# A change to a kernel

A Trainium2 kernel in raw Bass. Each change is traced through the code before it is run; then its result is given, and at the end why.

## The inputs

From the reference program:

~~~python
kernel_name = 'mk_adaln_ffn_d2_seqx_r4_0a4ad8'
~~~

The reference program's inputs, by name, type and shape:

~~~text
x: float32 [32, 64, 1024]
itok_B_0_15: int32 [32]
itok_B_2_6: int32 [32]
L0_cond_weights: float32 [16, 64, 64]
L0_ffn_W_base: float32 [1024, 1024]
L0_ffn_b_base: float32 [1024]
L0_ffn_enc0: float32 [32, 1024]
L0_ffn_enc1: float32 [8, 1024]
L0_ffn_coefs0: float32 [3, 1024, 32]
L0_ffn_coefs1: float32 [3, 1024, 8]
L0_ffn_mask0: bool [3, 1024, 32]
L0_ffn_mask1: bool [3, 1024, 8]
L1_cond_W_gate: float32 [2752, 1024]
L1_cond_W_up: float32 [2752, 1024]
L1_cond_W_down: float32 [1024, 2752]
L1_cond_A_gate: float32 [1, 16, 16, 1024]
L1_cond_B_gate: float32 [1, 16, 2752, 16]
L1_cond_A_up: float32 [1, 16, 16, 1024]
L1_cond_B_up: float32 [1, 16, 2752, 16]
L1_cond_A_down: float32 [1, 16, 16, 2752]
L1_cond_B_down: float32 [1, 16, 1024, 16]
L1_ffn_weight: float32 [1024, 1024]
L1_ffn_bias: float32 [1024]
~~~

## The kernel

This version passes the check below. Parts that the changes do not touch are left out, as marked.

~~~python
from contextlib import ExitStack
import concourse.bass as bass
from concourse import mybir
F32 = mybir.dt.float32
F32R = mybir.dt.float32r
U8 = mybir.dt.uint8
ALU = mybir.AluOpType
ACT = mybir.ActivationFunctionType
P = 128
H = 1024
KC = H // P
F = 2752
PT = 3
NQ = F // (P * PT)
TILES = NQ * PT
# ... lines 16 to 22 left out
RANK = 16
# ... lines 24 to 26 left out
NAT_SLOTS = 3
NAT_X, NAT_W, NAT_REM, NAT_FIRST, NAT_SIGN, NAT_GU = 0, 4, 12, (13, 14, 17), 15, 15
NAT_UNITS = 57
SPLIT_SLOTS = 3
SPLIT_X, SPLIT_W, SPLIT_AG, SPLIT_AU, SPLIT_REM, SPLIT_GU, SPLIT_BD = 0, 4, 12, 13, 14, 15, 57
SPLIT_UNITS = 60
# ... lines 33 to 39 stand in the diff
PART_PIECES = len(PART)
PIECES = len(HEAD) + (NQ - 1) * PART_PIECES + len(LAST)
LOW_PIECES = PIECES - 2 * KC
PART_LOWS = PART_PIECES - 2
assert PIECES % 2 == 0 and PART_PIECES % 2 == 0
def first_of(name):
    return HEAD.index(name) if name in HEAD else len(HEAD) + (PART if name in PART else LAST).index(name)
def lows_before(c):
    return sum(not x.startswith("S") for x in (HEAD + PART)[:max(0, c)])
ACTS = TILES + 1
START = 1
# ... lines 51 to 54 left out
STAGE = 2 + KC
DOWNS = STAGE * NQ
DOWN_BANKS = (3, 4, 5, 3, 4, 5, 3, 4, 5, 3)
LAST_BANKS = (3, 4, 5, 0, 1, 2, 3, 4, 5, 3)
ADDED = STAGE
# ... lines 60 to 62 left out
def build_layers(nc, x, cond_index, lora_index, cond_w, W_base, b_base, enc0, enc1, coefs, masks, fourier, scratch,
                 W_gate, W_up, W_down, A_gate, B_gate, A_up, B_up, A_down, B_down, sign_w, bias, identity,
                 own_batch, out):
    with ExitStack() as ctx:
        def sb(name, shape, dtype):
            return ctx.enter_context(nc.sbuf_tensor(name, shape, dtype))
        def sem(name):
            return ctx.enter_context(nc.semaphore(name))
        with ExitStack() as early:
            def early_sb(name, shape, dtype=F32):
                return early.enter_context(nc.sbuf_tensor(name, shape, dtype))[:]
# ... lines 74 to 83 left out
        with ExitStack() as late:
            late.enter_context(nc.sbuf_tensor("below_out", [P, 2 * KC * G + 7168], F32))
# ... lines 86 to 88 left out
        lora_b = sb("lora_b", [P, 3, PT, 2, P], F32R)
# ... lines 90 to 106 left out
        nat_b = sb("nat_b", [P, 2, 4, 2, PT * RANK], F32)
# ... lines 108 to 118 left out
        ps = ctx.enter_context(nc.psum_tensor("ps", [P, 8, 512], F32))
        ident_in, const_in, const_set = sem("ident_in"), sem("const_in"), sem("const_set")
        coef_in, enc_in = sem("coef_in"), sem("enc_in")
        table_in = [sem(f"table_in{i}") for i in range(4)]
        base_in = [sem(f"base_in{i}") for i in range(BASE_SLOTS)]
        kept_step, wsum_done, g_psum, g_read = sem("kept_step"), sem("wsum_done"), sem("g_psum"), sem("g_read")
        base_turned, w_psum, w_added = sem("base_turned"), sem("w_psum"), sem("w_added")
        w_stored = [sem(f"w_stored{u}") for u in range(KC)]
        nat_full = [sem(f"nat_full{i}") for i in range(NAT_SLOTS)]
        nat_c_full = [sem(f"nat_c_full{p}") for p in range(4)]
        nat_down_full, nat_b_full = sem("nat_down_full"), sem("nat_b_full")
        nat_a_full = [sem("nat_a_full0"), sem("nat_a_full1")]
        nat_b_rem_full, nat_ad_full, nat_sign_full = sem("nat_b_rem_full"), sem("nat_ad_full"), sem("nat_sign_full")
        pool_passed = sem("pool_passed")
        plain_hi, plain_lo = sem("plain_hi"), sem("plain_lo")
        piece_turned, piece_hi, piece_lo = sem("piece_turned"), sem("piece_hi"), sem("piece_lo")
        mix_hi, mix_lo = sem("mix_hi"), sem("mix_lo")
        mixed_psum, mixed_hi, mixed_lo = sem("mixed_psum"), sem("mixed_hi"), sem("mixed_lo")
        xt_copied = sem("xt_copied")
        x1_psum, x1_sum, x1_hi, x1_lo = sem("x1_psum"), sem("x1_sum"), sem("x1_hi"), sem("x1_lo")
# ... lines 139 to 145 stand in the diff
        down_psum, down_added = sem("down_psum"), sem("down_added")
        down_hi, down_lo = sem("down_hi"), sem("down_lo")
        out_psum, out_read = sem("out_psum"), sem("out_read")
        out_sum, out_turned = sem("out_sum"), sem("out_turned")
        out_stored = [sem("out_stored0"), sem("out_stored1")]
        block = ctx.enter_context(nc.Block())
        def nat_filled(g, q, n):
            return (NAT_UNITS // NAT_SLOTS * g + PART_UNITS // NAT_SLOTS * q + (n // NAT_SLOTS + 1)) * 128
        def piece_number(g, q, c):
            return PIECES * g + PART_PIECES * q + c
# ... lines 156 to 158 left out
        def _(sp):
            def constants():
                sp.dma_start(own_sb[:], own_batch).then_inc(const_in, 16)
# ... lines 162 to 167 left out
            def load_base(u):
                if u >= BASE_SLOTS:
                    sp.wait_ge(base_turned, u - BASE_SLOTS + 1)
                for hq in range(4):
                    sp.dma_start(base[32 * hq:32 * hq + 32, u % BASE_SLOTS], base_rows[u, hq])\
                      .then_inc(base_in[u % BASE_SLOTS], 16)
            x_rows = x.rearrange("(n p) c -> n p c", p=P)
            part_rows = [a[0:FB, :].rearrange("(q fq ff j) (hq c) -> q ff fq j hq c", q=NQ, fq=4, j=PT, hq=4)
                         for a in (W_gate, W_up)]
            rest_rows = [a[FB:F, :].rearrange("(fq ff) (hq c) -> hq ff fq c", fq=2, hq=4) for a in (W_gate, W_up)]
            sign_rows = sign_w.rearrange("(b u o) (hq c) -> u hq o b c", u=KC, b=4, hq=4)
            down_rows = W_down[:, 0:FB].rearrange("(b h) (q fq c) -> q fq h b c", h=32, q=NQ, fq=4)
            down_rest = W_down[:, FB:F].rearrange("(b h) (fq c) -> fq h b c", h=32, fq=2)
            before = {NAT_W + u + 3: ("plain", 4 + u) for u in range(KC)}
            before |= {NAT_X + 3 + p: ("plain", p) for p in range(4)}
            before |= {NAT_REM + 3: ("piece", "REM")}
            before |= {NAT_FIRST[0] + 3: ("piece", "G0"), NAT_FIRST[1] + 3: ("piece", "U0")}
            def free_nat(g, q, n):
                if n >= NAT_GU + 3:
                    name = ("nextB", "nextU0", "nextG1", "U1", "G2", "U2")[n - NAT_GU - 3]
                    c = first_of(name) + (3 if name == "nextB" else 2)
                    if n < NAT_GU + 6:
                        c -= PART_PIECES
                    sp.wait_ge(piece_turned, piece_number(g, q, c))
                elif n >= 3:
                    kind, what = before[n]
                    if kind == "plain":
                        sp.wait_ge(plain_lo, 12 * g + what + 1)
                    else:
                        sp.wait_ge(piece_turned, piece_number(g, 0, first_of(what) + 2))
            def nat_quadrant(hq, n):
                return nat[32 * hq:32 * hq + 32, n % NAT_SLOTS, :].rearrange("p (b c) -> p b c", b=4)
            def load_gate_up(g, q, n, part, k):
                free_nat(g, q, n)
                for hq in range(4):
                    src = part_rows[k % 2][bass.ds(part, 1), :, :, k // 2, hq, :].rearrange("a f b c -> (a f) b c")
                    sp.dma_start(nat_quadrant(hq, n), src).then_inc(nat_full[n % NAT_SLOTS], 32)
            def load_down(part):
                for fq in range(4):
                    sp.dma_start(nat_down[32 * fq:32 * fq + 32],
                                 down_rows[bass.ds(part, 1), fq].rearrange("a h b c -> (a h) b c"))\
                      .then_inc(nat_down_full, 16)
            def load_sign(g, i):
                n = NAT_SIGN + i
                free_nat(g, 0, n)
                for hq in range(4):
                    sp.dma_start(nat_quadrant(hq, n), sign_rows[6 + i, hq]).then_inc(nat_full[n % NAT_SLOTS], 32)
            def load_sign_part(g, q):
                sp.wait_ge(piece_turned, piece_number(g, q - 1, first_of("Sq") + 2))
                for hq in range(4):
                    sp.dma_start(nat_a[32 * hq:32 * hq + 32, 1],
                                 sign_rows[bass.ds(q, 1), hq].rearrange("a o b c -> (a o) b c"))\
                      .then_inc(nat_sign_full, 16)
            out_rows = out.rearrange("(g n t) (hq a c) -> g hq a t n c", g=NG, t=32, hq=4, a=2)
            def load_x(g, p, ahead=None):
# ... lines 223 to 225 left out
                elif ahead is not None:
                    sp.wait_ge(piece_turned, piece_number(ahead, NQ - 1, first_of(("U1", "G2", "U2")[p]) + 2))
                sp.dma_start(nat[:, n % NAT_SLOTS, :], x_rows[bass.ds(4 * g + p, 1)].rearrange("a p c -> (a p) c"))\
                  .then_inc(nat_full[n % NAT_SLOTS], 128)
            def load_weight(g, u):
                n = NAT_W + u
                free_nat(g, 0, n)
                sp.wait_ge(w_stored[u], 16)
                sp.dma_start(nat[:, n % NAT_SLOTS, :], scratch[u]).then_inc(nat_full[n % NAT_SLOTS], 128)
            def store(g):
                for half in range(2):
                    sp.wait_ge(out_turned, START + 8 * g + 4 * half + 4)
                    for hq in range(4):
                        sp.dma_start(out_rows[bass.ds(g, 1), hq, half].rearrange("a t n c -> (a t) n c"),
                                     out_halves[half][32 * hq:32 * hq + 32]).then_inc(out_stored[half], 16)
            def load_down_rest(g):
                sp.wait_ge(piece_turned, piece_number(g, NQ - 1, first_of("D2") + 2))
                for quadrant in range(4):
                    sp.dma_start(nat_down[32 * quadrant:32 * quadrant + 32, :, 0:32], down_rest[quadrant % 2])\
                      .then_inc(nat_down_full, 16)
            def group(g):
                free_nat(g, 0, NAT_REM)
                for t in range(2):
                    for hq in range(4):
                        sp.dma_start(nat_quadrant(hq, NAT_REM)[:, 2 * t:2 * t + 2, :], rest_rows[t][hq])\
                          .then_inc(nat_full[NAT_REM % NAT_SLOTS], 16)
                for k in range(2):
                    load_gate_up(g, 0, NAT_FIRST[k], 0, k)
                sp.wait_ge(out_stored[1], 64 * (START + g))
                load_down(0)
                for i in range(2):
                    load_sign(g, i)
                load_gate_up(g, 0, NAT_FIRST[2], 0, 2)
                with sp.Fori(0, NQ - 1) as q:
                    load_sign_part(g, q)
                    for k in range(3, 6):
                        load_gate_up(g, q, NAT_GU + k, q, k)
                    for k in range(2):
                        load_gate_up(g, q, NAT_GU + PART_UNITS + k, q + 1, k)
                    sp.wait_ge(piece_turned, piece_number(g, q, first_of("D2") + 2))
                    load_down(q + 1)
                    load_gate_up(g, q, NAT_GU + PART_UNITS + 2, q + 1, 2)
                for k in range(3, 6):
                    load_gate_up(g, NQ - 1, NAT_GU + k, NQ - 1, k)
            sp.dma_start(act_f[:, 0:P], identity).then_inc(ident_in, 16)
            for p in range(3):
                load_x(0, p)
            for i in range(2):
                sp.dma_start(coef[i], coefs[i].rearrange("e (p c) r -> p e (c r)", c=KC)).then_inc(coef_in, 16)
                sp.dma_start(coef_mask[i], masks[i].rearrange("e (p c) r -> p e (c r)", c=KC)).then_inc(coef_in, 16)
            load_x(0, 3)
            table_rows = fourier.rearrange("(p c) n -> p c n", c=KC)
            for i in range(4):
                sp.dma_start(table[:, 2 * i:2 * i + 2], table_rows[:, 2 * i:2 * i + 2]).then_inc(table_in[i], 16)
            sp.dma_start(enc[0:R0, :], enc0).then_inc(enc_in, 16)
            sp.dma_start(enc[R0:RL, :], enc1).then_inc(enc_in, 16)
            for u in range(BASE_SLOTS):
                load_base(u)
            for semaphore in out_stored:
                sp.sem_inc(semaphore, 64 * START)
# ... lines 286 to 288 left out
            sp.wait_ge(plain_lo, 4)
            for slot in range(NAT_SLOTS):
                sp.sem_inc(nat_full[slot], 128 * sum(n % NAT_SLOTS == slot for n in range(NAT_W, NAT_W + KC)))
# ... lines 292 to 305 left out
            for s in range(2):
                sp.wait_ge(out_stored[s], 64 * (START + NG))
        @block.gpsimd
        def _(pool):
# ... lines 310 to 346 left out
            def load_b(index, part):
                for b, i in enumerate(index):
                    for t in range(2):
                        pool.dma_start(nat_b[32 * (b // 2):32 * (b // 2) + 32, t, :, b % 2, :],
                                       b_rows[t][bass.ds(part, 1), bass.ds(i, 1)].rearrange("q a f b c -> (q a f) b c"))\
                            .then_inc(nat_b_full, 16)
# ... lines 353 to 357 left out
            def wait_turned(g, q, name, pieces):
                wait(piece_turned, piece_number(g, q, first_of(name) + pieces))
            def group(g):
# ... lines 361 to 368 left out
                wait_turned(g, 0, "ADREM", 1)
                load_ad(index, 0)
                with pool.Fori(0, NQ - 1) as q:
                    wait_turned(g, q - 1, "nextB", 3)
# ... lines 373 to 386 left out
        HALVES = ((slice(0, P // 2), slice(0, G // 2)), (slice(P // 2, P), slice(G // 2, G)))
        def rest_columns(kind):
            return lora_b_rem[:, kind].rearrange("p t (n f) -> p (t n) f", n=2)[:, 0::3, :]
        def bank_of(c):
            return ps[:, T_BANK + c % 2, :]
# ... lines 392 to 403 left out
        def _(act):
            def copy(dst, src):
                return act.activation(dst, src, ACT.Copy)
            def slot_read(g, q, m):
                if m < 3:
                    act.wait_ge(down_psum, START + DOWNS * g)
                elif m < SPLIT_W + 3:
                    act.wait_ge(mixed_psum, START + 8 * g + 2 * (m - 3) + 2)
                elif m < SPLIT_AG + 3:
                    act.wait_ge(x1_psum, 8 * g + m - 3 - SPLIT_W + 1)
# ... lines 414 to 420 stand in the diff
            def plain_unit(g, i, n, m):
                act.wait_ge(nat_full[n % NAT_SLOTS], nat_filled(g, 0, n))
                slot_read(g, 0, m)
                copy(*tiled(i, split[:, m % SPLIT_SLOTS, 0, :], nat[:, n % NAT_SLOTS, :])).then_inc(plain_hi, 1)
            def piece(g, q, c, dst, src, func=ACT.Copy):
                act.wait_ge(piece_turned, piece_number(g, q, c) + 1)
                act.activation(dst, src, func).then_inc(piece_hi, 1)
            def doubled(g, q, c, dsts, src):
                act.wait_ge(piece_turned, piece_number(g, q, c) + 1)
                for dst, (rows, _) in zip(dsts, HALVES):
                    for to, _ in HALVES:
                        last = copy(dst[to], src[rows])
                last.then_inc(piece_hi, 1)
            def unit(g, q, name, m):
                c = first_of(name)
                slot_read(g, q, m)
                for half in range(2):
                    piece(g, q, c + half, split[:, m % SPLIT_SLOTS, 0, 512 * half:512 * half + 512], bank_of(c + half))
            def sign_unit(g, q, name, u):
                c = first_of(name)
                for half in range(2):
                    piece(g, q, c + half, sign_target(u, half),
                          bank_of(c + half).rearrange("p (m o) -> p m o", m=4), ACT.Sign)
            def down_tile(g, q, j):
                c = first_of(f"D{j}")
                act.wait_ge(down_psum, START + DOWNS * g + STAGE * q)
# ... lines 447 to 456 stand in the diff
                act.wait_ge(nat_c_full[p], 32 * (g + 1))
                act.wait_ge(mixed_psum, START + 8 * g + max(0, 2 * p - 2))
                copy(mix[:, p % 2, 0, :], nat_c[:, p, :]).then_inc(mix_hi, 1)
            def mixing(g, e):
                p, kh = e // 2, e % 2
                b0, b1 = S1_BANKS[e % 3]
                src = ps[:, b0:b1, :].rearrange("p a (k n t) -> p (a k) n t", k=2, n=2)
# ... lines 464 to 466 left out
            def x1_tile(g, u):
                act.wait_ge(x1_sum, 8 * g + u + 1)
                copy(x1[:, 0, u, :], acc[:, u, :]).then_inc(x1_hi, 1)
            def rank(g, n):
                act.wait_ge(rank_sum, 3 * g + n + 1)
                for rows, tokens in HALVES:
# ... lines 473 to 483 left out
            def act_rest(g):
                act.wait_ge(up_read, START + ACTS * g)
                act.wait_ge(rest_psum, g + 1)
                for (_, tokens), (other, _) in zip(HALVES, HALVES[::-1]):
                    last = act.activation(gated[other, tokens], ps[0:64, 2, tokens], ACT.Silu)
                last.then_inc(gate_read, 1)
                act.wait_ge(rank_lo, START + 3 * g + 2)
                copy(act_f[0:64, 256:512], ps[64:128, 2, 256:512]).then_inc(rest_moved, 1)
                act.wait_ge(up_read, START + ACTS * g + 1)
                for (_, tokens), (other, _) in zip(HALVES, HALVES[::-1]):
                    last = copy(rest_in[other, 0, tokens], act_f[other, tokens])
                last.then_inc(act_hi, 1)
            def act_tile(g, q, j):
                act.wait_ge(up_read, START + ACTS * g + PT * q + j + 1)
                act.wait_ge(gate_psum, TILES * g + PT * q + j + 1)
                act.activation(gated[:], ps[:, 2 * j % 3, :], ACT.Silu).then_inc(gate_read, 1)
                act.wait_ge(up_read, START + ACTS * g + PT * q + j + 2)
                copy(acts[:, 0, j, :], act_f[:]).then_inc(act_hi, 1)
            def last_weights(g, q, name, slot_of):
                c = first_of(name)
                for half in range(2):
                    cols = slice(512 * half, 512 * half + 512)
                    act.wait_ge(piece_turned, piece_number(g, q, c + half) + 1)
# ... lines 507 to 509 left out
            def part(g, q, last):
# ... lines 511 to 531 left out
                lora_b_tiles(g, q, "nextB", q + 1)
# ... lines 533 to 539 left out
            def weight_unit(g, u):
                plain_unit(g, 4 + u, NAT_W + u, SPLIT_W + u)
# ... lines 542 to 545 left out
            def mixing_all(g, weights):
                for e in range(8):
# ... lines 548 to 553 left out
                    if weights and e in (3, 5, 7):
                        weight_unit(g, e // 2 - 1)
            def store_weight(u):
                act.wait_ge(w_added, 2 * u + 2)
                act.dma_start(scratch[u], base_t[:, u]).then_inc(w_stored[u], 16)
            def first_layer_all(g, making):
                for u in range(KC):
                    x1_tile(g, u)
                    if making and u < 4:
                        store_weight(u + 4)
                    if u < 5:
                        if making:
# ... lines 566 to 577 stand in the diff
                act.wait_ge(out_psum, START + 8 * g)
                doubled(g, 0, c, [rest_columns(kind) for kind in range(2)],
                        bank_of(c)[:, 0:P].rearrange("p (t f) -> p t f", t=2))
            def group(g, last):
                act.wait_ge(x1_psum, 8 * g + KC)
                act.wait_ge(out_stored[0], 64 * (START + g))
                rank(g, 0)
# ... lines 585 to 599 stand in the diff
                down_ranks(g)
                for m in range(KC):
                    if m == 1:
                        act.wait_ge(down_psum, START + DOWNS * (g + 1))
                    act.wait_ge(down_added, ADDED + DOWNS * (g + 1) - KC + m + 1)
                    copy(down(0, m), acc[:, m, :]).then_inc(down_hi, 1)
# ... lines 606 to 622 left out
        def _(dve):
            def lo(dst, full, hi):
                return dve.tensor_tensor(dst, full, hi.bitcast(F32), ALU.subtract)
            def plain_unit(g, i, n, m):
                s = m % SPLIT_SLOTS
                dve.wait_ge(plain_hi, 12 * g + i + 1)
                lo(*tiled(i, split[:, s, 1, :], nat[:, n % NAT_SLOTS, :], split[:, s, 0, :])).then_inc(plain_lo, 1)
            def turn(g, q, c, dst, src):
                if c < 2:
                    dve.wait_ge(piece_lo, START + LOW_PIECES * g)
                else:
                    dve.wait_ge(piece_hi, piece_number(g, q, c - 1))
                    dve.wait_ge(piece_lo, START + low_number(g, q, c - 1))
                dve.transpose(dst, src).then_inc(piece_turned, 1)
            def piece_low(g, q, c, dst, src, hi):
                dve.wait_ge(piece_hi, piece_number(g, q, c) + 1)
                lo(dst, src, hi).then_inc(piece_lo, 1)
            def doubled_low(g, q, c, kinds, src):
                dve.wait_ge(piece_hi, piece_number(g, q, c) + 1)
                for kind, (rows, _) in enumerate(HALVES):
                    last = lo(kinds[2][rows], src[rows], kinds[kind][rows])
                last.then_inc(piece_lo, 1)
# ... lines 645 to 653 left out
            def weight_unit(g, q, name, n, m):
                dve.wait_ge(nat_full[n % NAT_SLOTS], nat_filled(g, q, n))
                c = first_of(name)
                turn_unit(g, q, c, nat[:, n % NAT_SLOTS, :])
                unit_lows(g, q, c, m)
# ... lines 659 to 663 left out
            def last_lows(g, q, name, slot_of):
                c = first_of(name)
                for half in range(2):
                    cols = slice(512 * half, 512 * half + 512)
                    dve.wait_ge(piece_hi, piece_number(g, q, c + half) + 1)
# ... lines 669 to 672 left out
            def b_down_unit(g, q):
                dve.wait_ge(nat_a_full[0], 128 * (2 * g + 2))
                c = first_of("BD")
                rows = nat_a[:, 0].rearrange("p a c -> p (a c)").rearrange("p (q m s r) -> p m q r s", q=4, m=KC, s=2)
                for half in range(2):
                    if c + half >= 2:
                        dve.wait_ge(piece_hi, piece_number(g, q, c + half - 1))
# ... lines 680 to 684 left out
                    t.then_inc(piece_turned, 1)
# ... lines 686 to 690 left out
            def sign_part(g, q):
                dve.wait_ge(nat_sign_full, 64 * ((NQ - 1) * g + q + 1))
                turn_unit(g, q, first_of("Sq"), nat_a[:, 1].rearrange("p b c -> p (b c)"))
            def down_tile(g, q, j):
                c = first_of(f"D{j}")
                dve.wait_ge(nat_down_full, 64 * (8 * g + q + 1))
                rows = nat_down[:].rearrange("p (q m) (f j) -> p m q f j", q=4, j=PT)
# ... lines 698 to 704 left out
            def down_rest(g, q):
                c = first_of("DREM")
                dve.wait_ge(nat_down_full, 64 * (8 * g + 8))
                rows = nat_down[:, :, 0:32].rearrange("p (q m) f -> p m q f", q=4)
                for half in range(2):
                    turn(g, q, c + half, bank_of(c + half).rearrange("p (m q h) -> p m q h", m=4, q=4),
                         rows[:, 4 * half:4 * half + 4])
            def a_down_rest(g):
                c = first_of("ADREM")
                dve.wait_ge(nat_ad_full, 128 * (9 * g + 2))
                turn(g, 0, c, bank_of(c)[:, 0:P].rearrange("p (b a) -> p b a", b=4), nat_ad[:, :, 0:32])
                dve.wait_ge(piece_hi, piece_number(g, 0, c) + 1)
                for i, ((_, _), (other, _)) in enumerate(zip(HALVES, HALVES[::-1])):
                    last = lo(ad_rest[other, 1 - i, :], bank_of(c)[other, 64 * i:64 * i + 64], ad_rest[other, i, :])
                last.then_inc(piece_lo, 1)
            def a_down_tiles(g, q):
                c = first_of("AD")
                dve.wait_ge(nat_ad_full, 128 * (9 * g + q + 3))
                turn(g, q, c, bank_of(c)[:, 0:PT * P].rearrange("p (j b a) -> p j b a", j=PT, b=4),
# ... lines 724 to 741 stand in the diff
                turn(g, 0, c, bank_of(c)[:, 0:P].rearrange("p (n r s) -> p n r s", n=4, r=RANK),
                     nat_b_rem[:].rearrange("p t fq s r -> p (t fq) r s"))
                doubled_low(g, 0, c, [rest_columns(kind) for kind in range(3)],
                            bank_of(c)[:, 0:P].rearrange("p (t f) -> p t f", t=2))
            def cond(g, p):
                dve.wait_ge(mix_hi, 4 * g + p + 1)
                lo(mix[:, p % 2, 2, :], nat_c[:, p, :], mix[:, p % 2, 0, :]).then_inc(mix_lo, 1)
            def mixing(g, e):
                p, kh = e // 2, e % 2
                b0, b1 = S1_BANKS[e % 3]
                src = ps[:, b0:b1, :].rearrange("p a (k n t) -> p (a k) n t", k=2, n=2)[:, :, 0, :]
# ... lines 753 to 755 left out
            def x1_total(g, u):
                dve.wait_ge(x1_psum, 8 * g + u + 1)
                dve.wait_ge(xt_copied, 8 * g + 8)
                dve.scalar_tensor_tensor(out=acc[:, u, :], in0=ps[:, X1_BANKS[u], :], scalar=b_col[:, u:u + 1],
                                         in1=acc[:, u, :], op0=ALU.add, op1=ALU.add).then_inc(x1_sum, 1)
# ... lines 761 to 763 left out
            def rank(g, n):
# ... lines 765 to 767 left out
                dve.wait_ge(act_lo, START + ACTS * g)
# ... lines 769 to 774 left out
            def down_columns(g):
                dve.wait_ge(down_added, ADDED + DOWNS * (g + 1) - KC)
                dve.wait_ge(act_lo, START + ACTS * (g + 1))
                dve.tensor_tensor(act_f[:].rearrange("p (h t) -> p h t", h=2), acc[:, KC:, 0:256], acc[:, KC:, 256:512],
                                  ALU.add).then_inc(ranks_added, 1)
            def down_ranks(g):
                dve.wait_ge(ranks_moved, g + 1)
                for rows, tokens in HALVES:
                    last = dve.tensor_tensor(act_f[rows, tokens], act_f[rows, tokens], gated[rows, tokens], ALU.add)
                last.then_inc(ranks_whole, 1)
                dve.wait_ge(ranks_whole, g + 1)
                for i, (rows, tokens) in enumerate(HALVES):
                    t = act_f[rows, tokens].rearrange("p (b s) -> p b s", b=4)
                    last = dve.tensor_tensor(t, t, own_sb[rows, 4 * i:4 * i + 4].unsqueeze(2).to_broadcast([64, 4, S]),
# ... lines 789 to 794 left out
            def act_rest(g):
                dve.wait_ge(gate_read, ACTS * g + 1)
                dve.wait_ge(rest_moved, g + 1)
                dve.tensor_tensor(act_f[64:128, 0:256], ps[64:128, 2, 0:256], gated[64:128, 0:256], ALU.mult)
                dve.tensor_tensor(act_f[0:64, 256:512], gated[0:64, 256:512], act_f[0:64, 256:512], ALU.mult)\
                   .then_inc(up_read, 1)
                dve.wait_ge(act_hi, ACTS * g + 1)
                for (_, tokens), (other, _) in zip(HALVES, HALVES[::-1]):
                    last = lo(rest_in[other, 1, tokens], act_f[other, tokens], rest_in[other, 0, tokens])
                last.then_inc(act_lo, 1)
            def act_tile(g, q, j):
                n = ACTS * g + PT * q + j + 1
                dve.wait_ge(up_psum, START + TILES * g + PT * q + j + 1)
                dve.wait_ge(gate_read, n + 1)
                dve.wait_ge(act_lo, START + n)
                dve.tensor_tensor(act_f[:], ps[:, (2 * j + 1) % 3, :], gated[:], ALU.mult).then_inc(up_read, 1)
                dve.wait_ge(act_hi, n + 1)
                lo(acts[:, 1, j, :], act_f[:], acts[:, 0, j, :]).then_inc(act_lo, 1)
            def down_first(g, i):
                if i == 0:
                    dve.wait_ge(x1_lo, 8 * g + KC)
                dve.wait_ge(down_psum, START + DOWNS * g + i + 1)
                dve.tensor_copy(acc[:, i, :], ps[:, DOWN_BANKS[i], :]).then_inc(down_added, 1)
            def down_add(g, q, i):
                n = DOWNS * g + STAGE * q + i + 1
                dve.wait_ge(down_psum, START + n)
                dve.wait_ge(down_added, ADDED + n - STAGE)
                dve.tensor_tensor(acc[:, i, :], ps[:, DOWN_BANKS[i], :], acc[:, i, :], ALU.add).then_inc(down_added, 1)
            def down_add_last(g, i):
                row = (KC + i) % STAGE
                dve.wait_ge(down_psum, START + DOWNS * (g + 1) - STAGE + i + 1)
                dve.wait_ge(down_added, ADDED + DOWNS * (g + 1) - STAGE)
                dve.tensor_tensor(acc[:, row, :], ps[:, LAST_BANKS[i], :], acc[:, row, :], ALU.add)\
                   .then_inc(down_added, 1)
# ... lines 829 to 831 left out
            def part(g, q, last, add=down_add):
# ... lines 833 to 858 left out
                lora_b_tiles(g, q, "nextB", q + 1)
# ... lines 860 to 884 left out
            def made_unit(u):
                s = (SPLIT_W + u) % SPLIT_SLOTS
                dve.wait_ge(plain_hi, 4 + u + 1)
                lo(split[:, s, 1, :], base_t[:, u], split[:, s, 0, :]).then_inc(plain_lo, 1)
# ... lines 889 to 918 left out
            def add_weight(u):
                dve.wait_ge(base_turned, u + 1)
                for half in range(2):
                    part_t = base_t[:, u, 512 * half:512 * half + 512]
                    dve.wait_ge(w_psum, 2 * u + half + 1)
                    dve.tensor_tensor(part_t, ps[:, weight_bank(u, half), :], part_t, ALU.add).then_inc(w_added, 1)
            def low_rank_rows(e):
# ... lines 926 to 935 left out
                dve.tensor_copy(near, ps[0:RL, 6, :]).then_inc(g_read, 1)
                dve.wait_ge(g_read, 2)
                dve.tensor_tensor(far, near, ps[0:RL, 7, :], ALU.subtract).then_inc(g_read, 1)
                dve.wait_ge(g_read, 3)
                dve.tensor_tensor(near, ps[0:RL, 7, :], near, ALU.add).then_inc(g_read, 1)
# ... lines 941 to 952 left out
                for u in range(5, KC):
                    turn_base(u)
            def first_layer_all(g, making):
                for u in range(KC):
                    x1_total(g, u)
# ... lines 958 to 968 stand in the diff
                        adapter_unit(g, "AG", 0, SPLIT_AG)
                    elif u == 6:
                        adapter_unit(g, "AU", 1, SPLIT_AU)
                    else:
                        weight_unit(g, 0, "REM", NAT_REM, SPLIT_REM)
                    x1_low(g, u)
                lora_b_rest(g)
            def group(g, last):
                rank(g, 0)
# ... lines 978 to 989 stand in the diff
                part(g, NQ - 1, True)
                for m in range(1, KC):
                    down_low(g, m)
                if not last:
                    mixing_ahead(g + 1)
                for half in range(2):
                    dve.wait_ge(out_stored[half], 64 * (START + g))
                    if half:
                        dve.wait_ge(piece_turned, piece_number(g, NQ - 1, first_of("DREM") + 2))
# ... lines 999 to 1009 left out
            for semaphore in (piece_lo, mix_lo, up_read, out_read, out_sum, out_turned, rank_lo, act_lo):
                dve.sem_inc(semaphore, START)
            dve.sem_inc(down_added, ADDED)
# ... lines 1013 to 1021 left out
        def _(pe):
# ... lines 1023 to 1028 left out
            def mixing(g, e, before):
                p, kh = e // 2, e % 2
                if kh == 0:
                    pe.wait_ge(plain_lo, 12 * g + p + 1)
# ... lines 1033 to 1048 left out
            def first_layer(g, u, half=None):
                m = SPLIT_W + u
                pe.wait_ge(plain_lo, 12 * g + 4 + u + 1)
                if half == 0:
                    pe.wait_ge(mixed_lo, 8 * g + 4)
                if u >= 5:
                    pe.wait_ge(x1_sum, 8 * g + u - 2)
# ... lines 1056 to 1064 left out
            def adapter_product(dst, kinds, n, last):
                for kind, (_, tokens) in enumerate(HALVES):
                    pe.matmul(dst[:, tokens], kinds[kind], lora_t[:, n, 1, tokens], start=False, stop=False)
                return pe.matmul(dst, kinds[2], lora_t[:, n, 0, :], start=False, stop=last)
            def wait_unit(g, q, name):
                pe.wait_ge(piece_lo, START + low_number(g, q, first_of(name) + 2))
            def of_x1(dst, m, last, wait=lambda k: None):
                for k in range(KC):
                    wait(k)
                    mm = product(dst, stationary(m, k), [x1[:, s, k, :] for s in range(2)], k == 0, last and k == KC - 1)
                return mm
            def rank(g, n):
                wait_unit(g, 0, ("AG", "AU")[n])
                pe.wait_ge(x1_sum, 8 * g + (6, 7)[n])
                of_x1(ps[:, (2, 0)[n], :], SPLIT_AG + n, True, lambda k: pe.wait_ge(x1_lo, 8 * g + k + 1))\
                    .then_inc(rank_psum, 1)
            def gate_up_rest(g):
# ... lines 1082 to 1088 stand in the diff
                for t in range(2):
                    mm = adapter_product(ps[:, 2, :], [lora_b_rem[:, kind, t, :] for kind in range(3)], t, t == 1)
                mm.then_inc(rest_psum, 1)
            def gate_up_weight(g, q, k, name, in_part, first=False):
                t, j = k % 2, k // 2
                pe.wait_ge(piece_lo, START + low_number(g, in_part, first_of(name) + 2))
                if t == 0:
                    pe.wait_ge(up_read, START + ACTS * g + PT * q + j)
                elif j == 0:
                    if not first:
                        pe.wait_ge(up_read, START + ACTS * g + PT * q + 1)
                else:
                    pe.wait_ge(gate_read, ACTS * g + PT * q + j + 1)
                of_x1(ps[:, k % 3, :], SPLIT_GU + k, False)
            def gate_up_adapter(g, q, k):
                t, j = k % 2, k // 2
                if k == 0:
                    pe.wait_ge(piece_lo, START + low_number(g, q - 1, first_of("nextB") + 3))
# ... lines 1107 to 1113 left out
            def down_part(g, q, last):
                pe.wait_ge(piece_lo, START + low_number(g, q, first_of("AD") + 1))
                banks = LAST_BANKS if last else DOWN_BANKS
                rank_banks = LAST_BANKS[0:2] if last else DOWN_BANKS[KC:]
                def ranks(half, js, stop):
                    tokens = HALVES[half][1]
                    for j in js:
                        mm = pe.matmul(ps[:, rank_banks[half], :].rearrange("p (s t) -> p s t", s=2),
                                       lora_ad[:, j, 2 * half:2 * half + 2, :].rearrange("p b r -> p (b r)"),
                                       acts[:, :, j, tokens], start=(j == 0), stop=(stop and j == PT - 1))
                    return mm
                def ranks_rest(half):
                    rows, tokens = HALVES[1 - half][0], HALVES[half][1]
                    return pe.matmul(ps[:, rank_banks[half], :].rearrange("p (s t) -> p s t", s=2),
                                     ad_rest[rows].rearrange("p b r -> p (b r)"), rest_in[rows, :, tokens],
                                     start=False, stop=True)
                def tiles(i, js, stop=True):
                    m = i - 2 if last else i
                    for j in js:
                        mm = product(ps[:, banks[i], :], [down_w[:, s, j, m, :] for s in range(2)],
                                     [acts[:, s, j, :] for s in range(2)], j == 0, stop and j == PT - 1)
                    return mm
                def last_products(i):
                    for half, (_, tokens) in enumerate(HALVES):
                        mm = product(ps[:, banks[i], tokens], stationary(SPLIT_BD + half, i - 2),
# ... lines 1139 to 1145 stand in the diff
                    for i in range(3):
                        tiles(i, (0, 1))
                    pe.wait_ge(act_lo, START + ACTS * g + PT * q + 4)
                    for i in range(3):
                        tiles(i, (2,)).then_inc(down_psum, 1)
                    for i in range(3, KC):
                        bank_read(i)
                        tiles(i, range(PT)).then_inc(down_psum, 1)
                    for half in range(2):
                        bank_read(KC + half)
                        ranks(half, range(PT), True).then_inc(down_psum, 1)
                    return
# ... lines 1158 to 1176 stand in the diff
            def sign_product(g, o, m):
                for s in range(2):
                    mm = pe.matmul(ps[:, OUT_BANKS[o], :], signs[:, m, P * o:P * o + P], down(s, m),
                                   start=(m == 0 and s == 0), stop=(m == KC - 1 and s == 1))
                if m == KC - 1:
                    mm.then_inc(out_psum, 1)
            def mixing_all(g, before=None, making=False):
                for e in range(8):
                    if e == 6 and making:
# ... lines 1186 to 1225 left out
            def group(g, last):
# ... lines 1227 to 1241 left out
                pe.wait_ge(up_read, START + ACTS * (g + 1))
# ... lines 1243 to 1307 left out
~~~

## The check

Each version is built for the chip and then run in the instruction-level simulator with its race detector on. The run must end, and the outputs must be finite and agree with the reference within bounds. A version can fail by a data race, a semaphore race, a deadlock, NaN or inf, wrong values, a read of memory that it has not written, or a refusal by the build. The simulator fills memory that was never written with NaN and refuses most reads of bytes that still belong to an earlier tile. The race detector takes semaphore waits and drains, with what follows from them, as order. Queue order serves between TensorE's matmuls and transposes, except in the row-tile case below; on another engine it does not order a compute instruction's write after an earlier compute instruction's read, whatever the distance. It also counts as data races, when nothing orders them, two engines on one PSUM bank and 32-partition quadrant, reads included; two matmuls from different row tiles of one tiling mode into one bank and quadrant; and two Pool instructions in which different Q7 cores both read or both write the same 16 partitions, the cores being counted from each operand's start partition. A wait on an engine's compute instruction covers its earlier compute instructions. Most reads of SBUF or PSUM bytes last written under another tensor's name are refused, padding included.

## Change 1, to the kernel above

~~~diff
--- before.py
+++ after.py
@@ -33,7 +33,7 @@
 PART_UNITS = 6
 assert NAT_UNITS % NAT_SLOTS == SPLIT_UNITS % SPLIT_SLOTS == PART_UNITS % NAT_SLOTS == 0
 HEAD = (["B"] * 3 + ["AG"] * 2 + ["AU"] * 2 + ["REM"] * 2 + ["BREM"] + ["G0"] * 2 + ["U0"] * 2
-        + ["ADREM"] + ["S6"] * 2 + ["S7"] * 2 + ["G1"] * 2)
+        + ["G1"] * 2 + ["ADREM"] + ["S6"] * 2 + ["S7"] * 2)
 PART = (["U1"] * 2 + ["D0"] * 2 + ["G2"] * 2 + ["D1"] * 2 + ["U2"] * 2 + ["D2"] * 2 + ["AD"] + ["nextG0"] * 2
         + ["Sq"] * 2 + ["nextB"] * 3 + ["nextU0"] * 2 + ["nextG1"] * 2)
 LAST = PART[:13] + ["BD"] * 2 + ["DREM"] * 2
@@ -139,7 +139,7 @@
         rank_psum = sem("rank_psum")
         rank_sum, rank_hi, rank_lo = sem("rank_sum"), sem("rank_hi"), sem("rank_lo")
         ranks_added, ranks_moved, ranks_whole = sem("ranks_added"), sem("ranks_moved"), sem("ranks_whole")
-        rest_psum, rest_moved = sem("rest_psum"), sem("rest_moved")
+        rest_read, rest_psum, rest_moved = sem("rest_read"), sem("rest_psum"), sem("rest_moved")
         gate_psum, up_psum = sem("gate_psum"), sem("up_psum")
         gate_read, up_read = sem("gate_read"), sem("up_read")
         act_hi, act_lo = sem("act_hi"), sem("act_lo")
@@ -414,7 +414,7 @@
                 elif m < SPLIT_REM + 3:
                     act.wait_ge(rank_psum, 2 * g + m - 3 - SPLIT_AG + 1)
                 elif m == SPLIT_REM + 3:
-                    act.wait_ge(rest_psum, g + 1)
+                    act.wait_ge(rest_read, g + 1)
                 else:
                     k = m - 3 - SPLIT_GU
                     act.wait_ge(up_psum if k % 2 else gate_psum, (START if k % 2 else 0) + TILES * g + PT * q + k // 2 + 1)
@@ -447,10 +447,10 @@
                 for half in range(2):
                     piece(g, q, c + half, down_w[:, 0, j, 4 * half:4 * half + 4, :],
                           bank_of(c + half).rearrange("p (m h) -> p m h", m=4))
-            def lora_b_tiles(g, q, name, part):
+            def lora_b_tiles(g, q, name, part, js=range(PT)):
                 c = first_of(name)
                 act.wait_ge(up_psum, START + TILES * g + PT * part)
-                for j in range(PT):
+                for j in js:
                     doubled(g, q, c + j, [lora_b[:, kind, j].rearrange("p t f -> p (t f)") for kind in range(2)],
                             bank_of(c + j)[:, 0:256])
             def cond(g, p):
@@ -566,12 +566,13 @@
                             made_unit(3 + u)
                         else:
                             weight_unit(g, 3 + u)
-                        if u == 4:
-                            if making:
-                                act.wait_ge(plain_lo, 12)
-                                for v in range(KC):
-                                    act.wait_ge(w_stored[v], 16)
+                        if making and u == 4:
+                            act.wait_ge(plain_lo, 12)
+                            for v in range(KC):
+                                act.wait_ge(w_stored[v], 16)
                             lora_b_tiles(g, 0, "B", 0)
+                        if not making and u >= 2:
+                            lora_b_tiles(g, 0, "B", 0, (u - 2,))
                     else:
                         unit(g, 0, ("AG", "AU", "REM")[u - 5], SPLIT_W + 3 + u)
                 c = first_of("BREM")
@@ -585,15 +586,15 @@
                 unit(g, 0, "G0", SPLIT_GU)
                 rank(g, 1)
                 unit(g, 0, "U0", SPLIT_GU + 1)
+                unit(g, 0, "G1", SPLIT_GU + 2)
                 c = first_of("ADREM")
                 act.wait_ge(piece_turned, piece_number(g, 0, c) + 1)
                 for i, ((_, _), (other, _)) in enumerate(zip(HALVES, HALVES[::-1])):
                     wrote = copy(ad_rest[other, i, :], bank_of(c)[other, 64 * i:64 * i + 64])
                 wrote.then_inc(piece_hi, 1)
+                act_rest(g)
                 sign_unit(g, 0, "S6", 6)
                 sign_unit(g, 0, "S7", 7)
-                act_rest(g)
-                unit(g, 0, "G1", SPLIT_GU + 2)
                 with act.Fori(0, NQ - 1) as q:
                     part(g, q, False)
                 part(g, NQ - 1, True)
@@ -724,18 +725,21 @@
                      nat_ad[:].rearrange("p b (f j) -> p j b f", j=PT))
                 piece_low(g, q, c, lora_ad[:, :, 1:3, :],
                           bank_of(c)[:, 0:PT * P].rearrange("p (j h r) -> p j h r", j=PT, h=2), lora_ad[:, :, 0::3, :])
+            def lora_b_turn(g, q, name, j):
+                c = first_of(name) + j
+                rows = nat_b[:].rearrange("p t fq s (j r) -> p j (t fq) r s", j=PT)
+                turn(g, q, c, bank_of(c)[:, 0:256].rearrange("p (n r s) -> p n r s", n=8, r=RANK), rows[:, j])
+            def lora_b_low(g, q, name, j):
+                c = first_of(name) + j
+                doubled_low(g, q, c, [lora_b[:, kind, j].rearrange("p t f -> p (t f)") for kind in range(3)],
+                            bank_of(c)[:, 0:256])
             def lora_b_tiles(g, q, name, part):
-                c = first_of(name)
                 dve.wait_ge(nat_b_full, 256 * (NQ * g + part + 1))
-                rows = nat_b[:].rearrange("p t fq s (j r) -> p j (t fq) r s", j=PT)
-                def low(j):
-                    doubled_low(g, q, c + j, [lora_b[:, kind, j].rearrange("p t f -> p (t f)") for kind in range(3)],
-                                bank_of(c + j)[:, 0:256])
                 for j in range(PT):
-                    turn(g, q, c + j, bank_of(c + j)[:, 0:256].rearrange("p (n r s) -> p n r s", n=8, r=RANK), rows[:, j])
+                    lora_b_turn(g, q, name, j)
                     if j > 0:
-                        low(j - 1)
-                low(PT - 1)
+                        lora_b_low(g, q, name, j - 1)
+                lora_b_low(g, q, name, PT - 1)
             def lora_b_rest(g):
                 c = first_of("BREM")
                 dve.wait_ge(nat_b_rem_full, 256 * (g + 1))
@@ -958,11 +962,18 @@
                     if making and u < 4:
                         add_weight(u + 4)
                     if u < 5:
+                        if not making and u >= 2:
+                            if u == 2:
+                                dve.wait_ge(x1_sum, 8 * g + 2)
+                                dve.wait_ge(nat_b_full, 256 * (NQ * g + 1))
+                            lora_b_turn(g, 0, "B", u - 2)
                         if making:
                             made_unit(3 + u)
                         else:
                             first_weight_unit(g, 3 + u)
-                        if u == 4:
+                        if not making and u >= 2:
+                            lora_b_low(g, 0, "B", u - 2)
+                        if making and u == 4:
                             dve.wait_ge(x1_sum, 8 * g + 2)
                             lora_b_tiles(g, 0, "B", 0)
                     elif u == 5:
@@ -978,12 +989,12 @@
                 weight_unit(g, 0, "G0", NAT_FIRST[0], SPLIT_GU)
                 rank(g, 1)
                 weight_unit(g, 0, "U0", NAT_FIRST[1], SPLIT_GU + 1)
+                weight_unit(g, 0, "G1", NAT_FIRST[2], SPLIT_GU + 2)
                 a_down_rest(g)
+                act_rest(g)
                 sign_unit(g, 0)
                 sign_unit(g, 1)
-                act_rest(g)
                 dve.wait_ge(out_stored[0], 64 * (START + g))
-                weight_unit(g, 0, "G1", NAT_FIRST[2], SPLIT_GU + 2)
                 part(g, 0, False, lambda g, q, i: down_first(g, i))
                 with dve.Fori(1, NQ - 1) as q:
                     part(g, q, False)
@@ -1082,7 +1093,7 @@
                 wait_unit(g, 0, "REM")
                 pe.wait_ge(x1_sum, 8 * g + 8)
                 pe.wait_ge(rank_sum, 3 * g + 1)
-                of_x1(ps[:, 2, :], SPLIT_REM, False)
+                of_x1(ps[:, 2, :], SPLIT_REM, False).then_inc(rest_read, 1)
             def gate_up_rest_adapter(g):
                 pe.wait_ge(piece_lo, START + low_number(g, 0, first_of("BREM") + 1))
                 pe.wait_ge(rank_lo, START + 3 * g + 2)
@@ -1139,7 +1150,8 @@
                                      [rest_in[:, s, tokens] for s in range(2)], False, half == 1)
                     mm.then_inc(down_psum, 1)
                 def bank_read(i):
-                    pe.wait_ge(down_added, ADDED + DOWNS * g + STAGE * q + max(0, i - 2))
+                    user = max((n + 1 for n in range(i) if banks[n] == banks[i]), default=0)
+                    pe.wait_ge(down_added, ADDED + DOWNS * g + STAGE * q + user)
                 pe.wait_ge(act_lo, START + ACTS * g + PT * q + 3)
                 bank_read(0)
                 if not last:
@@ -1158,19 +1170,23 @@
                 for half in range(2):
                     ranks(half, (0, 1), False)
                 tiles(2, (0, 1))
+                pe.wait_ge(up_read, START + ACTS * g + PT * q + 3)
+                tiles(3, (0, 1))
                 pe.wait_ge(act_lo, START + ACTS * g + PT * q + 4)
                 for half in range(2):
                     ranks(half, (2,), False)
                     ranks_rest(half).then_inc(down_psum, 1)
-                tiles(2, (2,), False)
+                for i in (2, 3):
+                    tiles(i, (2,), False)
                 pe.wait_ge(up_read, START + ACTS * (g + 1))
-                for i in (3, 4, 5):
+                for i in (4, 5, 6, 7):
+                    bank_read(i)
                     tiles(i, range(PT), False)
                 pe.wait_ge(piece_lo, START + LOW_PIECES * (g + 1))
                 pe.wait_ge(rank_lo, START + 3 * g + 3)
-                for i in (2, 3, 4, 5):
+                for i in range(2, 8):
                     last_products(i)
-                for i in range(6, STAGE):
+                for i in (8, 9):
                     bank_read(i)
                     tiles(i, range(PT), False)
                     last_products(i)
~~~

### Trace

1. The hunks in order.
 - HEAD: G1 moves from after S7 to right after U0.
 - `rest_read` is a new semaphore.
 - ACT `slot_read` for m == SPLIT_REM+3 waits on `rest_read` instead of `rest_psum`.
 - ACT `lora_b_tiles` gains `js`.
 - ACT `first_layer_all`: B pieces at u = 2, 3, 4 when not making.
 - ACT `group`: G1 before ADREM, `act_rest` before the signs.
 - DVE `lora_b_tiles` is split into `lora_b_turn` and `lora_b_low`.
 - DVE `first_layer_all`: turn and low placed round the weight unit.
 - DVE `group`: the same reorder as on ACT.
 - PE `gate_up_rest`: increments `rest_read`.
 - PE `bank_read`: the count is computed from `banks`.
 - PE last `down_part`: tile 3 (bank 0) early, tiles 4 to 7 before the adapter waits.

2. Piece numbers. New HEAD: B 0-2, AG 3-4, AU 5-6, REM 7-8, BREM 9, G0 10-11, U0 12-13, G1 14-15, ADREM 16, S6 17-18, S7 19-20, length 21. Before, ADREM was 14, S6 15-16, S7 17-18, G1 19-20. PART has 24 pieces; `first_of("Sq")` = 36, `first_of("nextB")` = 38, `nextU0` = 41, `nextG1` = 43. HEAD still has 17 lows and 21 pieces, so PIECES, LOW_PIECES and the parity assertion are unchanged.

3. Do transposes still alternate banks safely? `turn` waits `piece_hi` for c-1 and `piece_lo` for `low_number(c-1)`, both derived from HEAD. Bank is T_BANK + c % 2, so piece c waits for piece c-2 to be read. DVE and ACT both follow G1, ADREM, S6, S7. This closes by `dve.wait_ge(piece_hi, piece_number(g, q, c - 1))`.

4. Does the G1 split slot get freed? m = 17, slot 17 % 3 = 2, previous user REM, m = 14. Its readers are the matmuls of `of_x1(ps[:, 2, :], SPLIT_REM, False)`, whose last one now increments `rest_read`. One increment per group against `g + 1`. The tensor engine page of the Trainium skill says matmuls complete in program order, so this closes.

5. Does the earlier `act_rest` cycle? DVE performs G1 lows and the ADREM low first, then waits `gate_read`. ACT has copied ADREM and then needs `rest_psum`. That needs the BREM low and `rank_lo` 3g+2, both earlier on DVE and ACT. Where PE places `gate_up_rest_adapter` among the group's products is left out. All 17 head lows precede `act_rest` on DVE, so no low wait inside HEAD can block it.

6. B pieces in the non-making path. At u = 2, 3, 4 DVE turns piece 0, 1, 2, does the plain unit's lo, then the B low. ACT does the plain unit's hi, then the B copy. Piece 2's turn needs `piece_hi` for piece 0 and the low of piece 0, both done at u = 2. The orders agree, and `nat_b_full` and `x1_sum` are waited at u = 2. X1_BANKS and the mixing banks are left out, so nothing more is claimed there.

7. `bank_read`. For DOWN_BANKS, i = 3 gives 1 and i = 9 gives 7, equal to the old i-2. For LAST_BANKS = (3,4,5,0,1,2,3,4,5,3): i = 4, 5 give 0; i = 6 gives 1; 7 gives 2; 8 gives 3; 9 gives 7. Each count above 0 is the count after the previous user's add; for i = 4, 5 (banks 1 and 2) LAST_BANKS has no earlier user. Open groups 2 to 7 sit in banks 5,0,1,2,3,4, all different, so no `first_mm` clears another's bits.

8. Bank 0 for tile 3: its last gate/up user is k = 3 (j = 1 up, (2·1+1) % 3 = 0). The read is followed by `up_read` reaching START + ACTS·g + 1 + PT·q + 2, which is the awaited +3. This closes. `bank_read(6)` and `bank_read(7)` need only the two rank adds, whose `down_psum` increments precede on PE; `rank_lo` 3g+3 needed them already.

9. Other users of HEAD positions: the SP loads. `free_nat` for n = 18 to 20 (NAT_GU+3 = 18) uses names from PART moved back by PART_PIECES, so they assume fixed places in HEAD. For q = 0:
 - n = 18: c = 38 + 3 - 24 = 17.
 - n = 19: c = 41 + 2 - 24 = 19.
 - n = 20: c = 43 + 2 - 24 = 21.
 Slots are 18 % 3 = 0, 19 % 3 = 1, 20 % 3 = 2. Previous users are n = 15 (S6, from `n = NAT_SIGN + i`), n = 16 (S7) and n = 17 (G1).

10. Old layout: S6 at 15-16 was turned when `piece_turned` reached 17, S7 at 17-18 at 19, G1 at 19-20 at 21. All three matched. New layout: S6 needs 19 and S7 needs 21, but the waits are still 17 and 19. Only G1's wait of 21 is more than enough.

11. Does another SP wait cover slot 0 in between? After `load_gate_up(g, 0, NAT_FIRST[2], 0, 2)`, which waits for U0 turned (14), comes `load_sign_part(g, 0)`. That waits for piece 36 + 2 - 24 = 14. Then `load_gate_up(g, 0, 18, 0, 3)` waits 17, met by ADREM's transpose (piece 16). SP therefore issues four DMAs into `nat[..., 0, :]` with no order to the two S6 transposes.

12. Is there some other order through DVE? After ADREM's turn, DVE still does its low and the whole of `act_rest`, which waits on ACT and PE, before `sign_unit(g, 0)`. That widens the gap. The body of DVE `sign_unit` is left out, but SP places the S6 rows only in nat slot 0, and its turns carry pieces 17 and 18. No SP wait covers them.

13. The new load's increments of `nat_full[0]` are also unordered against the sign load's. SP never waits for `nat_full[0]`. The DMA page of the Trainium skill says two DMAs through the same engine are not ordered. `nat_full[0]` can likewise be raised by n = 18 before the S6 wait, a semaphore ambiguity of the same origin. If the run went on, signs would be taken from W_up rows.

14. Pool's `wait_turned(g, 0, "ADREM", 1)` takes its number from HEAD. `wait_turned(g, q - 1, "nextB", 3)` gives 17 at q = 0, past both B (3) and ADREM (17). No fault there.

15. Weighing. The PSUM, slot and tile reorders close. The hard-aligned waits in `free_nat` for n = 18 and 19 do not: they release the S6 and S7 nat slots one unit early, in the first group, on every schedule. The overwriting DMA touches the bytes before its increment can confuse a semaphore wait, so a data race on `nat` is the forecast, ahead of the semaphore race and wrong values.

Verdict before the run: it fails with a data race (chance of passing: 4 in 100).

### Result

The version failed with a semaphore race.

~~~text
SemaphoreRace: DVE (I-3338) waits for semaphore $128 nat_full0 >= 768, which can be met by SP (I-165) (incremented it to 672), SP (I-166) (incremented it to 704), SP (I-167) (incremented it to 736), SP (I-168) (incremented it to 768) and also by SP (I-230) (incremented it to 800), SP (I-235) (incremented it to 832), SP (I-240) (incremented it to 864), SP (I-245) (incremented it to 896): on hardware the wait may pass after either.
~~~

## Trying a fix

Steps 10 and 13 found this. The wait for `nat_full0` >= 768 is S6's, n = 15; SP I-230 to I-245 raise it to 896 for n = 18. The repair must make n = 18 wait for `piece_turned` 19 and n = 19, on slot 1, for 21.

~~~diff
--- before.py
+++ after.py
@@ -185,6 +185,6 @@
             def free_nat(g, q, n):
                 if n >= NAT_GU + 3:
-                    name = ("nextB", "nextU0", "nextG1", "U1", "G2", "U2")[n - NAT_GU - 3]
-                    c = first_of(name) + (3 if name == "nextB" else 2)
+                    name = ("nextU0", "nextG1", "nextG1", "U1", "G2", "U2")[n - NAT_GU - 3]
+                    c = first_of(name) + 2
                     if n < NAT_GU + 6:
                         c -= PART_PIECES
~~~

At q = 0 the waits become 19, 21 and 21, past S6, S7 and G1. In later parts they are 43, 45 and 45 of the part before, whose weights SP has already requested, so no cycle appears. Pool's `nextB` wait still passes both B and ADREM. The remaining risk is a second fault in the left-out PSUM bank users of the early B turns or in PE's group order. Chance of passing: 73 in 100.

The patched version passed the check.

The run confirms that 19 and 21 close the fault, though not on a chip. The patch cures it, but orders more than needed from q = 1 on: n = 18 waits for `nextU0` at 43 where `nextG0` ends at 36 (without the patch it waits for `nextB` at 41), and n = 19 for `nextG1` at 45 where `nextU0` ends at 43 (without the patch it waits for 43). That the wait is S6's rests on the left-out `sign_unit`. No other printed place needs mending.

## Why change 1 failed

The deciding rule is the one for a wait for at least a count: an increment that the wait does not count, but that could help meet it in place of a counted one, is safe only when ordered after that wait or after the increments it counted. The n = 18 load had neither order against n = 15. In the passing kernel S6 sat at 15-16, so a count of 17 covered it, and 19 covered S7.

On a chip the results could be wrong: W_up rows may overwrite S6 rows before they are turned. Not run.

The trace in hindsight. Step 13 names the mechanism reported: "`nat_full[0]` can likewise be raised by n = 18 before the S6 wait". Step 15 went wrong by ranking the data race first because "The overwriting DMA touches the bytes before its increment can confuse a semaphore wait". That assumed the checker reports in the order of memory effects. A DVE unit waits for `nat_full` before it transposes, as `weight_unit` shows, so the ambiguous wait stands ahead of the reads. The printed code does not fix which report comes first.

Step 13 is too firm in "signs would be taken from W_up rows": the timing of the load against the S6 transposes decides that, so they only could be.

Step 15 also says "in the first group". The wait is `piece_number(g, q, c)`, so each group has the same early release.

The second fault, n = 19 waiting for 19 while S7 ends at 21, is real in the failing version and absent from the patched version. Its consequences were never reported. The reorders that step 15 says close passed in the patched version's run.

To carry over. When a list of pieces is reordered, recompute each slot-release wait whose number is derived from another piece's name less a period. Where a reload increments the same semaphore as the load before it, expect that the ambiguous wait may be reported before the overwrite.
